# A change to a kernel

A Trainium2 kernel in raw Bass. Each change is traced through the code before it is run; then its result is given, and at the end why.

## The inputs

From the reference program:

~~~python
kernel_name = 'mk_flamingo_gated_d1_seqx_r4_a3a7af'
~~~

The reference program's inputs, by name, type and shape:

~~~text
x: float32 [16, 256, 256]
ctx_1024: float32 [16, 256, 256]
g_xattn: float32 [1]
g_ffn: float32 [1]
L0_xattn_wq: float32 [256, 256]
L0_xattn_wk: float32 [256, 256]
L0_xattn_wv: float32 [256, 256]
L0_ffn_Wg: float32 [8, 256]
L0_ffn_W1: float32 [8, 704, 256]
L0_ffn_W2: float32 [8, 704, 256]
L0_ffn_W3: float32 [8, 256, 704]
~~~

## The kernel

This version passes the check below. Parts that the changes do not touch are left out, as marked.

~~~python
from contextlib import ExitStack
import numpy as np
import concourse.bass as bass
from concourse import mybir
ALU = mybir.AluOpType
ACT = mybir.ActivationFunctionType
F32 = mybir.dt.float32
BF16 = mybir.dt.bfloat16
F16 = mybir.dt.float16
I32 = mybir.dt.int32
U32 = mybir.dt.uint32
AX_X = mybir.AxisListType.X
P = 128
EPS = 1e-5
# ... lines 15 to 21 stand in the diff
    T = B * S
    KD = D // P
    KT = S // P
    NT = T // P
    KF = H // P
    HL = H - KF * P
    KH = KF + 1
    KM = 2 * KF + 1
# ... lines 30 to 33 left out
    ROW = D + 16
    W_AT, ID_AT = D, D + E
    RING = 10
    REGION = T + P
    MOE_TILES = (TOP_K * T + E * (P - 1)) // P
    BANK = 512
    ARENA = 6656
    COUNTED = 8
    COUNT_STEP = 13
    ROWS = 3
# ... lines 44 to 49 left out
    AT_STEP = {2: 0, 3: 1, 5: 2, 6: 3, 8: 4, 9: 5, 11: 6, 12: 7, 14: 8, 15: 9}
    AT_PAIR = {0: 10, 1: 11, 2: 12, 3: 13, 4: 14, 5: 15}
    IN_STEPS = len(AT_STEP)
    STEP_OF = {m: n for n, m in AT_STEP.items()}
# ... lines 54 to 56 left out
    assert EARLY * N2 <= TOP_K * S * COUNTED - E * (N2 - 1) and len(AT_PAIR) + 2 <= EARLY
    assert 2 * LATE >= 2 * LATE_PAIRS + SINGLES + E - 1 and PAIRS == 4 * EARLY and EARLY == 8
    PARTS = [(0, 0), (1, 0), (0, 1)]
# ... lines 60 to 65 stand in the diff
    W2_v = W2T.rearrange("(c p) (e h) -> p c e h", p=P, e=E)
    W3_v = W3T[0:KF * P].rearrange("(k p) e d -> p k e d", p=P)
    W3_w = W3T[KF * P:H]
    xs = nc.dram_tensor("rows_by_expert", (E * REGION, ROW), F32, kind="Internal").ap()
    with ExitStack() as ctx:
        def sb(name, shape, dt=F32):
            return ctx.enter_context(nc.sbuf_tensor(name, shape, dt))
        def sem(name):
            return ctx.enter_context(nc.semaphore(name))
        psum = ctx.enter_context(nc.psum_tensor("psum", [P, 8, BANK], F32))
        bank = [psum[:, i, :] for i in range(8)]
        arena = ctx.enter_context(nc.sbuf_tensor("arena", [P, ARENA], F32))
        def carve(at, shape, rows=P):
            n = int(np.prod(shape))
            assert at + n <= ARENA
            names = " ".join("abcd"[:len(shape)])
            flat = arena[0:rows, at:at + n]
            if len(shape) == 1:
                return flat
            return flat.rearrange(f"p ({names}) -> p {names}", **dict(zip("abcd", shape)))
# ... lines 86 to 90 left out
        halves = sb("halves", [P, 3, E], I32)
        w_scale = sb("w_scale", [P, 2], I32)
# ... lines 93 to 101 stand in the diff
        ones_f = sb("ones_f", [P, P])
        before = sb("before", [P, P], BF16)
# ... lines 104 to 107 left out
        token = sb("token", [P, NT], I32)
# ... lines 109 to 114 left out
        xa = sb("xa", [P, RING * KT, D])
        xn2r = sb("xn2r", [P, ROWS, KT, ROW])
        xn2f = carve(0, [KT, D])
        ctx_s = carve(1024, [2, KD, S])
        stats = sb("stats", [P, 2, KT, 6])
        mv1 = sb("mv1", [P, 2, KT, 2])
        mv2 = sb("mv2", [P, 2, KT, 2])
        var_eps = sb("var_eps", [P, 2, 2 * KT])
# ... lines 123 to 138 stand in the diff
        mask = sb("mask", [P, KT, E], BF16)
        seen = sb("seen", [P, 2, 2, E], BF16)
# ... lines 141 to 145 left out
        left = sb("left", [1, E], I32)
# ... lines 147 to 158 left out
        def x_at(m):
            return KT * (m % RING)
# ... lines 161 to 191 left out
        s_const = sem("s_const")
# ... lines 193 to 195 left out
        s_w = sem("s_w")
# ... lines 197 to 199 left out
        s_qk_copied = sem("s_qk_copied")
# ... lines 201 to 204 left out
        s_half = sem("s_half")
        s_scale = sem("s_scale")
        s_hi12 = sem("s_hi12")
# ... lines 208 to 218 stand in the diff
        s_x = [sem(f"s_x_{k}") for k in range(RING)]
        s_ctx = [sem(f"s_ctx{k}") for k in range(2)]
        s_st1 = sem("s_st1")
        s_st2 = sem("s_st2")
        s_mv1 = sem("s_mv1")
        s_mv2 = sem("s_mv2")
# ... lines 225 to 232 stand in the diff
        s_v_copied = sem("s_v_copied")
        s_sc = sem("s_sc")
        s_raw = sem("s_raw")
        s_max = sem("s_max")
        s_exp = sem("s_exp")
        s_pt = sem("s_pt")
        s_pt_copied = sem("s_pt_copied")
# ... lines 240 to 248 stand in the diff
        s_hot = sem("s_hot")
        s_mask = sem("s_mask")
        s_seen1 = sem("s_seen1")
        s_seen = sem("s_seen")
        s_rank = sem("s_rank")
        s_place = sem("s_place")
# ... lines 255 to 257 left out
        s_cnt = sem("s_cnt")
        s_plan = sem("s_plan")
# ... lines 260 to 269 left out
        s_u = sem("s_u")
        s_silu = sem("s_silu")
# ... lines 272 to 274 left out
        s_y = sem("s_y")
        s_y_copied = sem("s_y_copied")
# ... lines 277 to 294 stand in the diff
        ul_ps = flat_ps[HL:P, KF * N2:KH * N2]
        u_ps = flat_ps[:, KH * N2:KM * N2]
        g1_ps = psum[:, 0:2, 0:HB]
        u1_ps = psum[:, 2:4, 0:HB]
# ... lines 299 to 305 stand in the diff
            if pair(i):
                return [(2 * i + h, i, 2 * k4 + h) for h in range(2)]
# ... lines 308 to 312 left out
        def at_least(eng, s, v):
            if v > 0:
                eng.wait_ge(s, v)
        def live(m):
            return 0 <= m < B
        def half_of(m):
# ... lines 319 to 326 stand in the diff
                expert[u] = eng.snap(held[UNROLL - n + u], min_val=0, max_val=E - 1)
        def over_slots(eng, step, take=lambda i, n: None):
# ... lines 329 to 336 left out
        def _(sp):
            def load_x(m):
                if m >= RING:
                    sp.wait_ge(s_xn2, m - RING + 1)
                    sp.wait_ge(s_x2st[m % 2], 16 * ((m - RING) // 2 + 1))
                sp.dma_start(xa[:, x_at(m):x_at(m) + KT, :], x_v[m]).then_inc(s_x[m % RING], 16)
# ... lines 343 to 348 stand in the diff
                    sp.dma_start(w12_in[:, 0], W1_v[:, :, m // 2, :]).then_inc(s_w12[0], 16)
                else:
                    sp.dma_start(w12_in[:, 1, :, 0:HL], W2_v[:, :, m // 2, HM:H]).then_inc(s_w12[1], 16)
                    sp.dma_start(w12_in[:, 1, :, HL:H], W2_v[:, :, m // 2, 0:HM]).then_inc(s_w12[1], 16)
            def load_w3(e):
                at_least(sp, s_lo3, e)
                sp.dma_start(w3_in[:, 0:KF, :], W3_v[:, :, e, :]).then_inc(s_w3, 16)
                for half in range(2):
                    sp.dma_start(w3_in[half * HL:(half + 1) * HL, KF, :], W3_w[:, e, :]).then_inc(s_w3, 16)
# ... lines 358 to 383 stand in the diff
            sp.wait_ge(s_map, 1)
            for k in range(2):
                sp.wait_ge(s_scat[k], 16 * KT * TOP_K * ((COUNTED + 1 - k) // 2))
                sp.wait_ge(s_x2st[k], 16 * 4)
            pad_at = [sp.alloc_register(f"pad_at_{e}") for e in range(E)]
            def pads():
                sp.wait_ge(s_pad_at, 1)
                sp.load(pad_at, pad_i[0:1, :])
                for e in range(E):
                    at = sp.snap(pad_at[e], min_val=e * REGION, max_val=e * REGION + T)
                    sp.dma_start(xs[bass.ds(at, P), :], zrow[:]).then_inc(s_pad, 16)
            def all_rows():
                for k in range(2):
                    sp.wait_ge(s_scat[k], 16 * KT * TOP_K * (B // 2))
                sp.wait_ge(s_pad, 16 * E)
                sp.wait_ge(s_map, 2)
# ... lines 400 to 416 left out
        def _(pool):
# ... lines 418 to 474 left out
            def low_rows(m):
                r = m % ROWS
                pool.wait_ge(s_xf, m + 1)
                pool.wait_ge(s_xh, m + 1)
                pool.tensor_copy(xn2r[:, r, :, ID_AT].bitcast(I32), token[:, KT * m:KT * m + KT])
                pool.tensor_tensor(xn2r[:, r, :, D // 2:D].bitcast(F16), xn2f,
                                   xn2r[:, r, :, 0:D // 2].bitcast(F16), ALU.subtract).then_inc(s_xn2, 1)
# ... lines 482 to 490 left out
            def add_rows(i, h):
# ... lines 492 to 497 left out
                pool.indirect_dma_start(
                    out=out[:, :], out_offset=bass.IndirectOffsetOnAxis(ap=id_s[:, t8:t8 + 1], axis=0),
                    in_=y_s[:, t8 % 4, :], in_offset=None, compute_op=ALU.add).then_inc(s_add[t % 2], 16)
            for i in range(SLOTS + 1):
# ... lines 502 to 505 left out
                if i == 1:
                    for k in range(2):
                        pool.wait_ge(s_x2st[k], 16 * (B // 2))
                if i >= 2 and pair(i - 2):
                    add_rows(i - 2, 1)
                if i - 1 in AT_PAIR:
# ... lines 512 to 519 stand in the diff
            act.activation(qk[:], z_ps, ACT.Copy).then_inc(s_qk_copied, 1)
            def gates_of_branches():
                act.wait_ge(s_gate, 32)
                act.activation(tanh_g[:], gates[:], ACT.Tanh).then_inc(s_tanh, 1)
# ... lines 524 to 530 stand in the diff
                for t in range(KT):
# ... lines 532 to 540 stand in the diff
                act.dma_start(out_v[m], xa[:, x_at(m):x_at(m) + KT, :]).then_inc(s_x2st[m % 2], 16)
            def exponents(m):
# ... lines 543 to 547 left out
                ins.then_inc(s_exp, 1)
# ... lines 549 to 562 left out
            def copy_turned(i, k):
                n = N2 if pair(i) else P
                act.wait_ge(s_xt, i + 1)
                act.activation(xg_t[:, k, :, :, 0:n], xt_ps[:, :, :, 0:n], ACT.Copy).then_inc(s_xgt, 1)
            for n in range(-1, B):
                k, e = n % 2, n // 2
                if n == 0:
# ... lines 570 to 580 stand in the diff
                    norm_rows(AT_STEP[n])
                if live(n - 2):
# ... lines 583 to 585 left out
                if live(n):
                    act.wait_ge(s_scale, n + 1)
# ... lines 588 to 596 stand in the diff
                    squares(n + 1)
            held = [act.alloc_register(f"expert_{u}") for u in range(UNROLL)]
            expert = {}
            def gate(i, u):
                act.wait_ge(s_g, i + 1)
                at_least(act, s_hmul, i)
                if pair(i):
                    act.activation(act_g[HL:P, KF * N2:KH * N2], gl_ps, ACT.Silu,
                                   scale=w_unscale[0:HL, 0, bass.ds(expert[u], 1)].bitcast(F32))
                    act.activation(act_g[:, 0:KF * N2], g_ps, ACT.Silu,
                                   scale=w_unscale[:, 0, bass.ds(expert[u], 1)].bitcast(F32)).then_inc(s_silu, 1)
                else:
                    act.activation(act_g[:, 0:H].rearrange("p (b h) -> p b h", b=2), g1_ps, ACT.Silu,
                                   scale=w_unscale[:, 0, bass.ds(expert[u], 1)].bitcast(F32)).then_inc(s_silu, 1)
# ... lines 611 to 617 left out
            def copy_product(i, k4, h):
# ... lines 619 to 623 left out
                act.activation(y_s[:, t8 % 4, :], y_ps[t8 % 2], ACT.Copy, scale=wsum[:, t8:t8 + 1]).then_inc(s_y_copied, 1)
            def moe_step(i, j, k4, u, on):
# ... lines 626 to 634 left out
                if on(i - 2) and pair(i - 2):
# ... lines 636 to 642 stand in the diff
                    high(i, k)
                if at == 0:
                    store_rows(B - 2)
# ... lines 646 to 653 left out
        def _(pe):
# ... lines 655 to 661 left out
            pe.wait_ge(s_const, CONSTS)
            def turn(dst, src, rows, cols, ident=ident):
                for c in range(cols):
# ... lines 665 to 672 stand in the diff
                return ins
# ... lines 674 to 683 stand in the diff
            def values(m):
# ... lines 685 to 707 stand in the diff
            def turn_gathered(i, j, k):
                pe.wait_ge(s_row[k], landed(i, j))
                for half in range(2 if pair(i) else 1):
                    for h in range(2):
                        for c in range(KD):
                            at = h * (D // 2) + c * (P // 2)
                            ins = pe.transpose(xt_ps[:, h, c, half * P:(half + 1) * P],
                                               xg[:, k, half, at:at + P // 2].bitcast(F16), ident16[:])
# ... lines 716 to 773 stand in the diff
                    for q, w_part in enumerate((0, 1)):
                        for c in range(KD):
                            for x_part in range(2 - w_part):
                                ins = pe.matmul(flat_ps[:, j * N2:(j + 1) * N2], w12[w_part][:, c, bass.ds(e * (2 * H) + j * P, P)],
                                                xg_t[:, k, x_part, c, :], start=(q == 0 and c == 0 and x_part == 0),
                                                stop=(q == 1 and c == KD - 1))
                return ins
# ... lines 781 to 807 left out
            expert = {}
# ... lines 809 to 815 left out
            def moe_step(i, j, k4, u, on):
                k = k4 % 2
                at = i
                if on(i):
# ... lines 820 to 822 left out
                    at_least(pe, s_h5, i if pair(i) else PAIRS)
                    pe.wait_ge(s_xgt, i + 1)
# ... lines 825 to 830 stand in the diff
                            pe.wait_ge(s_lo12, 2 * E)
                            to_hidden(range(KF, KH), expert[u], k).then_inc(s_g, 1)
                            values(B - 1)
                        else:
                            to_hidden(range(KH), expert[u], k).then_inc(s_g, 1)
                    else:
                        to_hidden_rows(g1_ps[:, 0, 0:HL], HM, HL, expert[u], k)
                        to_hidden_rows(g1_ps[:, 0, HL:HB], 0, HB - HL, expert[u], k)
# ... lines 839 to 880 stand in the diff
                dve.tensor_scalar(scale_at, half_exp, -float(ONE), 203.0 * ONE, ALU.mult, ALU.add).then_inc(s_s, 1)
            def unscale(dst, half_exp, less):
                return dve.tensor_scalar(dst, half_exp, float(ONE), float((51 - less) * ONE), ALU.mult, ALU.add)
            def centre_router():
                dve.wait_ge(s_wg_sum, 1)
# ... lines 886 to 888 left out
                ins.then_inc(s_wg, 1)
# ... lines 890 to 922 left out
            def high_rows(m):
                k = m % 2
                h = half_of(m)
                dve.wait_ge(s_rstd, rstd_made(m))
                dve.scalar_tensor_tensor(out=shift[:, k, :], in0=mv2[:, k, :, 0], scalar=-1.0, in1=rstd[:, h, 0:KT],
                                         op0=ALU.mult, op1=ALU.mult).then_inc(s_shift, 1)
                if m >= ROWS:
                    dve.wait_ge(s_scat[(m - ROWS) % 2], 16 * KT * TOP_K * ((m - ROWS) // 2 + 1))
                for t in range(KT):
# ... lines 932 to 937 stand in the diff
                dve.tensor_tensor(place[:], rank_ps.rearrange("p (t e) -> p t e", t=KT),
                                  region_of[:].unsqueeze(1).to_broadcast([P, KT, E]), ALU.add).then_inc(s_place, 1)
                dve.wait_ge(s_place, m + 1)
                dve.tensor_tensor(placed[:], hot[:], place[:].unsqueeze(2).to_broadcast([P, KT, TOP_K, E]),
                                  ALU.mult).then_inc(s_placed, 1)
                dve.wait_ge(s_placed, m + 1)
                at_least(dve, s_scat[k], 16 * KT * TOP_K * (m // 2))
                with nc.allow_low_precision(reason="whole numbers below 2 ** 24"):
                    dve.tensor_reduce(slot_i[:, k, :], placed[:].rearrange("p t c e -> p (t c) e"), AX_X,
                                      ALU.add).then_inc(s_slot, 1)
# ... lines 948 to 953 stand in the diff
            def residual(m):
# ... lines 955 to 964 stand in the diff
                dve.wait_ge(s_x2, m + 1)
                at_least(dve, s_mv2, m)
# ... lines 967 to 971 left out
                    ins = dve.bn_aggr(mv2[:, m % 2, t, :], stats[:, 1, t, :])
# ... lines 973 to 985 stand in the diff
                                  iota_e[:].unsqueeze(1).unsqueeze(1).to_broadcast([P, KT, TOP_K, E]),
                                  ALU.is_equal).then_inc(s_hot, 1)
                dve.wait_ge(s_hot, m + 1)
                at_least(dve, s_rank, m)
                dve.tensor_tensor(mask[:], hot[:, :, 0, :], hot[:, :, 1, :], ALU.add).then_inc(s_mask, 1)
                dve.wait_ge(s_mask, m + 1)
                at_least(dve, s_seen, m)
# ... lines 993 to 999 stand in the diff
                dve.tensor_tensor(seen[:, 1 - k, 0, :], seen[:, k, 1, :], mask[:, 1, :], ALU.add).then_inc(s_seen, 1)
            def units():
                dve.wait_ge(s_half, B)
# ... lines 1003 to 1008 left out
                dve.scalar_tensor_tensor(out=unscale_y[:], in0=unscale_y[:], scalar=tanh_g[:, 1:2], in1=h_unit[:, 1, :].bitcast(F32),
                                         op0=ALU.mult, op1=ALU.mult).then_inc(s_unit, 1)
            plan = [0]
            def link(ins):
                plan[0] += 1
                ins.then_inc(s_plan, 1)
                dve.wait_ge(s_plan, plan[0])
            def full_pairs():
                plan[0] += 1
                dve.wait_ge(s_plan, plan[0])
                link(dve.tensor_scalar(ntile[:], cnt_i[:], N2.bit_length() - 1, None, ALU.logical_shift_right))
                dve.tensor_scalar(begin[:, 0:E], ntile[:], -float(N2), float(REGION), ALU.mult, ALU.add)
                link(dve.tensor_tensor(early_upto, upto[0:1], ntile[:].unsqueeze(1).to_broadcast([1, E, E]), ALU.mult))
                link(dve.tensor_reduce(ends[:, 0:E], early_upto, AX_X, ALU.add))
                link(dve.tensor_tensor(early_past, ends[:, 0:E].unsqueeze(1).to_broadcast([1, EARLY, E]),
                                       iota_t[:, 0:EARLY].unsqueeze(2).to_broadcast([1, EARLY, E]), ALU.is_le))
                dve.tensor_tensor(early_gaps, early_past, begin[:, 0:E].unsqueeze(1).to_broadcast([1, EARLY, E]), ALU.mult)
                link(dve.tensor_reduce(early_e, early_past, AX_X, ALU.add))
                dve.tensor_copy(e_i[:, 0:EARLY], early_e)
                link(dve.tensor_reduce(early_row, early_gaps, AX_X, ALU.add))
                link(dve.scalar_tensor_tensor(out=early_row, in0=iota_t[:, 0:EARLY], scalar=float(N2), in1=early_row,
                                              op0=ALU.mult, op1=ALU.add))
                early_rows = row_i[:, 0:2 * EARLY].rearrange("p (n h) -> p n h", h=2)
                dve.tensor_copy(early_rows[:, :, 0], early_row)
                dve.tensor_scalar(early_rows[:, :, 1], early_row, float(P), None, ALU.add).then_inc(s_map, 1)
                link(dve.tensor_tensor(done[:], ends[:, 0:E], ntile[:], ALU.subtract))
                dve.tensor_scalar(done[:], done[:], float(EARLY), None, ALU.min)
                link(dve.tensor_scalar(ends[:, 0:E], ends[:, 0:E], float(EARLY), None, ALU.min))
                link(dve.tensor_tensor(done[:], ends[:, 0:E], done[:], ALU.subtract))
# ... lines 1038 to 1049 left out
            def other_slots():
# ... lines 1051 to 1078 left out
                dve.tensor_scalar(row_i[:, 2 * PAIRS:MOE_TILES], late_row[:, LATE_PAIRS:LATE], begin[:, 0:1], pad_f[:, E - 1:E],
                                  ALU.add, ALU.min)
# ... lines 1081 to 1089 stand in the diff
                if n + 1 in AT_STEP and AT_STEP[n + 1] < n - 1:
                    second_moments(AT_STEP[n + 1])
# ... lines 1092 to 1097 left out
                if n == COUNT_STEP:
                    dve.wait_ge(s_cnt, 1)
                    dve.tensor_scalar(cnt_i[:], cnt_ps[0:1], 0.0, None, ALU.add).then_inc(s_plan, 1)
# ... lines 1101 to 1109 left out
                    lo12(n)
                if live(n - 1):
# ... lines 1112 to 1123 stand in the diff
            expert = {}
            def weights_and_rows(i, j, k4, e):
# ... lines 1126 to 1130 left out
                dve.tensor_scalar(wsum[:, at:at + n].unsqueeze(2), meta[:, k, 0:n, bass.ds(e, 1)], unscale_y[:, bass.ds(e, 1)], None,
                                  ALU.mult).then_inc(s_wsum, 1)
# ... lines 1133 to 1135 left out
                dve.tensor_copy(id_s[:, at:at + n].unsqueeze(2), meta[:, k, 0:n, E:E + 1].bitcast(I32)).then_inc(s_id, 1)
            def mixed(i, e):
                dve.wait_ge(s_silu, i + 1)
# ... lines 1139 to 1141 left out
            def combined(i, e):
                dve.wait_ge(s_u, i + 1)
                if pair(i):
                    dve.scalar_tensor_tensor(out=hid[:, 0:KF * N2], in0=u_ps, scalar=h_unit[:, 0, bass.ds(e, 1)].bitcast(F32),
                                             in1=act_g[:, 0:KF * N2], op0=ALU.mult, op1=ALU.mult).then_inc(s_hmul, 1)
                else:
                    dve.wait_ge(s_silu, i + 1)
# ... lines 1149 to 1151 left out
                    dve.scalar_tensor_tensor(out=hid[:, HL:HL + H].rearrange("p (b h) -> p b h", b=2), in0=u1_ps,
                                             scalar=h_unit[:, 0, bass.ds(e, 1)].bitcast(F32),
                                             in1=act_g[:, 0:H].rearrange("p (b h) -> p b h", b=2),
                                             op0=ALU.mult, op1=ALU.mult).then_inc(s_hmul, 1)
            def low(i, k):
# ... lines 1157 to 1159 left out
                dve.tensor_tensor(hid_p[k][0:HL, KF * n:KH * n], full[HL:P, KF * n:KH * n], hid_p[k][HL:P, KF * n:KH * n], ALU.subtract)
                dve.tensor_tensor(hid_p[k][:, KH * n:KM * n], full[:, 0:KF * n], hid_p[k][:, 0:KF * n], ALU.subtract).then_inc(s_lo, 1)
# ... lines 1162 to 1190 stand in the diff
def kernel(x, ctx_1024, g_xattn, g_ffn, L0_xattn_wq, L0_xattn_wk, L0_xattn_wv, L0_ffn_Wg, L0_ffn_W1, L0_ffn_W2, L0_ffn_W3):
    import concourse.bacc as bacc
    from concourse.bass_utils import run_bass_kernel_spmd
# ... lines 1194 to 1205 stand in the diff
        "W3T": np.transpose(L0_ffn_W3, (2, 0, 1)),
    }
# ... lines 1208 to 1217 left out
~~~

## The check

Each version is built for the chip and then run in the instruction-level simulator with its race detector on. The run must end, and the outputs must be finite and agree with the reference within bounds. A version can fail by a data race, a semaphore race, a deadlock, NaN or inf, wrong values, a read of memory that it has not written, or a refusal by the build. The simulator fills memory that was never written with NaN and refuses most reads of bytes that still belong to an earlier tile.

## Change 1, to the kernel above

~~~diff
--- before.py
+++ after.py
@@ -15,7 +15,7 @@
 TOP_K = 2
 ONE = 1 << 23
 XN_EXP = 11
-def gated_cross_attention_and_experts(nc, x, ctxT, g_xattn, g_ffn, wqT, wkT, wv, WgT, W1T, W2T, W3T, out):
+def gated_cross_attention_and_experts(nc, x, xT, ctxT, g_xattn, g_ffn, wqT, wkT, wv, wvT, WgT, W1T, W2T, W3T, out):
     B, S, D = x.shape
     E = WgT.shape[1]
     H = W3T.shape[0]
@@ -60,6 +60,7 @@
     CONSTS = 2
     UNROLL = 8
     x_v = x.rearrange("b (t p) d -> b p t d", p=P)
+    xT_v = xT.rearrange("b (c p) s -> b p c s", p=P)
     ctx_v = ctxT.rearrange("b (c p) s -> b p c s", p=P)
     out_v = out[0:T].rearrange("(b t p) d -> b p t d", p=P, t=KT)
     W1_v = W1T.rearrange("(c p) (e h) -> p c e h", p=P, e=E)
@@ -93,9 +94,9 @@
         w_unscale = sb("w_unscale", [P, 3, E], I32)
         wq_t = carve(5120, [KD, D])
         wk_t = carve(5632, [KD, D])
-        wv_s = sb("wv_s", [P, KD, D])
+        wv_s = sb("wv_s", [P, KD, D + E])
+        wv_t = carve(0, [KD, D])
         wg_s = sb("wg_s", [P, KD, E])
-        wg_c = sb("wg_c", [P, KD, E])
         qk = sb("qk", [P, KD, D])
         ident = sb("ident", [P, P])
         ident16 = sb("ident16", [P, P], F16)
@@ -123,16 +124,18 @@
         rstd = sb("rstd", [P, 2, 2 * KT])
         shift = sb("shift", [P, 2, KT])
         wq_mean = sb("wq_mean", [P, KD])
-        x_t = carve(3072, [KD, S])
-        z_s = carve(3584, [KD, S])
-        v_s = carve(4096, [2, KT, D])
+        x_t = [carve(3072, [KD, S]), carve(2304, [KD, S])]
+        z_s = carve(3584, [KD, S + E])
+        wg_c = z_s[:, :, S:S + E]
+        v_s = carve(4112, [2, KT, D + E])
         nmax = sb("nmax", [P, KT])
         nbias = sb("nbias", [P, 2, KT])
-        probs = carve(5120, [KT, S])
+        probs = carve(5168, [KT, S])
         sums = sb("sums", [P, 2, KT])
         rsum = sb("rsum", [P, KT])
-        probs_t = carve(5632, [KT, S])
-        x2_t = carve(6144, [KD, S])
+        probs_t = carve(5680, [KT, S])
+        logits = carve(6192, [B, KT, E])
+        x_logits = carve(6448, [2, KT, E])
         top8 = sb("top8", [P, KT, 8])
         idx8 = sb("idx8", [P, KT, 8], U32)
         hot = sb("hot", [P, KT, TOP_K, E])
@@ -208,11 +211,16 @@
         s_hi3 = sem("s_hi3")
         s_lo12 = sem("s_lo12")
         s_lo3 = sem("s_lo3")
+        s_wg_in = sem("s_wg_in")
         s_wg_sum = sem("s_wg_sum")
+        s_wvg = sem("s_wvg")
+        s_wvg_copied = sem("s_wvg_copied")
+        s_xw = sem("s_xw")
         s_wg = sem("s_wg")
         s_pool = sem("s_pool")
         s_x2st = [sem(f"s_x2st{k}") for k in range(2)]
         s_xf = sem("s_xf")
+        s_xt_in = [sem(f"s_xt_in{k}") for k in range(2)]
         s_xh = sem("s_xh")
         s_shift = sem("s_shift")
         s_dummy = sem("s_dummy")
@@ -225,8 +233,6 @@
         s_ve = sem("s_ve")
         s_rstd = sem("s_rstd")
         s_xn2 = sem("s_xn2")
-        s_t1 = sem("s_t1")
-        s_t1_copied = sem("s_t1_copied")
         s_z = sem("s_z")
         s_z_copied = sem("s_z_copied")
         s_v = sem("s_v")
@@ -240,9 +246,6 @@
         s_rsum = sem("s_rsum")
         s_pv = sem("s_pv")
         s_x2 = sem("s_x2")
-        s_t2 = sem("s_t2")
-        s_t2_copied = sem("s_t2_copied")
-        s_rt = sem("s_rt")
         s_rcopy = sem("s_rcopy")
         s_top = sem("s_top")
         s_idx = sem("s_idx")
@@ -277,18 +280,19 @@
         s_wsum = sem("s_wsum")
         s_id = sem("s_id")
         s_add = [sem(f"s_add{k}") for k in range(2)]
-        t1_ps = bank[0].rearrange("p (c s) -> p c s", c=KD)
+        pt_ps = bank[0].rearrange("p (t s) -> p t s", t=KT)
         z_ps = bank[1].rearrange("p (c s) -> p c s", c=KD)
-        v_ps = bank[2].rearrange("p (t d) -> p t d", t=KT)
-        sc_ps = bank[3].rearrange("p (t s) -> p t s", t=KT)
-        pt_ps = bank[4].rearrange("p (t s) -> p t s", t=KT)
-        o_ps = bank[5].rearrange("p (t d) -> p t d", t=KT)
-        t2_ps = bank[6].rearrange("p (c s) -> p c s", c=KD)
-        rt_ps = bank[7][:, 0:KT * E]
-        rank_ps = bank[7][:, 64:64 + KT * E]
-        cnt_ps = bank[7][:, 128:128 + E]
-        ssq_ps = bank[7][:, 192:194]
+        v_ps = psum[:, 2:4, 0:D + E]
+        sc_ps = psum[:, 4:6, 0:S]
+        xw_ps = psum[:, 4:6, S:S + E]
+        sc_and_xw_ps = psum[:, 4:6, 0:S + E]
+        last_pt_ps = bank[5].rearrange("p (t s) -> p t s", t=KT)
+        o_ps = psum[:, 6:8, 0:D + E]
+        rank_ps = bank[7][:, 320:320 + KT * E]
+        cnt_ps = bank[7][:, 384:384 + E]
+        ssq_ps = bank[7][:, 448:450]
         wg_sum_ps = bank[6][:, 0:E]
+        wvg_ps = bank[0][:, 0:KD * E].rearrange("p (c e) -> p c e", c=KD)
         flat_ps = psum[:].rearrange("p a b -> p (a b)")
         g_ps = flat_ps[:, 0:KF * N2]
         gl_ps = flat_ps[0:HL, KF * N2:KH * N2]
@@ -299,7 +303,6 @@
         ht_ps = flat_ps[:, 4 * BANK:4 * BANK + KH * P]
         xt_ps = bank[0].bitcast(F16).rearrange("p (h c s) -> p h c s", h=2, c=KD)
         y_ps = [bank[6][:, h * D:(h + 1) * D] for h in range(2)]
-        x10_ps = bank[1].rearrange("p (c s) -> p c s", c=KD)
         def pair(i):
             return i < PAIRS
         def tiles(i, k4):
@@ -319,8 +322,6 @@
             return (STEP_OF[m] + 1) % 2 if m < IN_STEPS else (m + 1) % 2
         def rstd_made(m):
             return STEP_OF[m] + 1 if m < IN_STEPS else B + 1 + m - IN_STEPS
-        def alone(m):
-            return m >= IN_STEPS or STEP_OF[m] - 1 not in AT_STEP
         def take_experts(eng, held, expert, i, n):
             eng.load(held[UNROLL - n:], e_i[0:1, bass.ds(i, n)])
             for u in range(n):
@@ -343,6 +344,9 @@
             def load_ctx(m):
                 at_least(sp, s_v, m - 1)
                 sp.dma_start(ctx_s[:, m % 2], ctx_v[m]).then_inc(s_ctx[m % 2], 16)
+            def load_xt(m):
+                at_least(sp, s_sc, m - 1)
+                sp.dma_start(x_t[m % 2], xT_v[m]).then_inc(s_xt_in[m % 2], 16)
             def load_w12(m):
                 at_least(sp, s_lo12, m - 1)
                 if m % 2 == 0:
@@ -358,26 +362,30 @@
             sp.dma_start(wq_t, wqT.rearrange("(c p) d -> p c d", p=P)).then_inc(s_wq, 16)
             sp.dma_start(wk_t, wkT.rearrange("(c p) d -> p c d", p=P)).then_inc(s_wk, 16)
             load_ctx(0)
+            sp.dma_start(wg_s[:], WgT.rearrange("(c p) e -> p c e", p=P)).then_inc(s_wg_in, 16)
+            load_xt(0)
+            load_w12(0)
+            sp.dma_start(wv_t, wvT.rearrange("(c p) d -> p c d", p=P)).then_inc(s_w, 16)
+            sp.dma_start(wv_s[:, :, 0:D], wv.rearrange("(c p) d -> p c d", p=P)).then_inc(s_w, 16)
             load_x(0)
-            sp.dma_start(wv_s[:], wv.rearrange("(c p) d -> p c d", p=P)).then_inc(s_w, 16)
-            load_x(1)
-            sp.dma_start(wg_s[:], WgT.rearrange("(c p) e -> p c e", p=P)).then_inc(s_w, 16)
             with nc.allow_non_contiguous_dma(reason="one gate to every partition"):
                 sp.dma_start(gates[:, 0:1], g_xattn.rearrange("(a n) -> a n", a=1).to_broadcast([P, 1])).then_inc(s_gate, 16)
                 sp.dma_start(gates[:, 1:2], g_ffn.rearrange("(a n) -> a n", a=1).to_broadcast([P, 1])).then_inc(s_gate, 16)
-            load_w12(0)
+            load_w12(1)
+            load_x(1)
             load_ctx(1)
+            load_xt(1)
+            load_w3(0)
             load_x(2)
             sp.wait_ge(s_const, CONSTS)
             sp.dma_start(out[T:T + P, :], zrow[:, 0:D]).then_inc(s_dummy, 16)
             load_x(3)
-            load_w3(0)
-            load_w12(1)
             for m in range(B):
                 if live(m + 4):
                     load_x(m + 4)
                 if live(m + 2):
                     load_ctx(m + 2)
+                    load_xt(m + 2)
                     load_w12(m + 2)
                 if m % 2 == 1 and live(m + 1):
                     load_w3((m + 1) // 2)
@@ -512,8 +520,6 @@
                     scatter(AT_PAIR[i - 1])
                 if i >= 1:
                     add_rows(i - 1, 0)
-                if i in AT_PAIR:
-                    low_rows(AT_PAIR[i])
         @block.scalar
         def _(act):
             act.wait_ge(s_qk, 1)
@@ -524,7 +530,7 @@
                 act.wait_ge(s_tanh, 1)
             def copy_probs(m):
                 act.wait_ge(s_pt, m + 1)
-                act.activation(probs_t, pt_ps, ACT.Copy).then_inc(s_pt_copied, 1)
+                act.activation(probs_t, pt_ps if m < B - 1 else last_pt_ps, ACT.Copy).then_inc(s_pt_copied, 1)
             def norm_rows(m):
                 act.wait_ge(s_shift, m + 1)
                 at_least(act, s_xn2, m)
@@ -532,9 +538,6 @@
                     ins = act.activation(xn2f[:, t, :], xa[:, x_at(m) + t, :], ACT.Identity,
                                          scale=rstd[:, half_of(m), t:t + 1], bias=shift[:, m % 2, t:t + 1])
                 ins.then_inc(s_xf, 1)
-            def copy_rows(m, at=t2_ps):
-                act.wait_ge(s_t2, m + 1)
-                act.activation(x2_t, at, ACT.Copy).then_inc(s_t2_copied, 1)
             def store_rows(m):
                 act.wait_ge(s_x2, m + 1)
                 at_least(act, s_x2st[m % 2], 16 * (m // 2))
@@ -570,11 +573,12 @@
                     gates_of_branches()
                 if live(n):
                     act.wait_ge(s_z, n + 1)
-                    act.activation(z_s, z_ps, ACT.Copy).then_inc(s_z_copied, 1)
+                    act.activation(z_s[:, :, 0:S], z_ps, ACT.Copy).then_inc(s_z_copied, 1)
+                    if n == 0:
+                        act.wait_ge(s_wvg, 1)
+                        act.activation(wv_s[:, :, D:D + E], wvg_ps, ACT.Copy).then_inc(s_wvg_copied, 1)
                     act.wait_ge(s_v, n + 1)
                     act.activation(v_s[:, k], v_ps, ACT.Copy, scale=tanh_g[:, 0:1]).then_inc(s_v_copied, 1)
-                if n in AT_STEP:
-                    copy_rows(AT_STEP[n])
                 if live(n - 1):
                     copy_probs(n - 1)
                 if n in AT_STEP:
@@ -588,9 +592,6 @@
                     act.activation(w12[0][:, :, n * H:(n + 1) * H], w12_in[:, k], ACT.Copy,
                                    scale=w_scale[:, 0:1].bitcast(F32)).then_inc(s_hi12, 1)
                     exponents(n)
-                if live(n + 1):
-                    act.wait_ge(s_t1, n + 2)
-                    act.activation(x_t, t1_ps, ACT.Copy).then_inc(s_t1_copied, 1)
                 if live(n) and k == 1 and n < B - 1:
                     high3(e)
                 if live(n + 1):
@@ -636,7 +637,6 @@
                     copy_product(i - 2, (k4 - 2) % 4, 1)
                 if at in AT_PAIR:
                     norm_rows(AT_PAIR[at])
-                    copy_rows(AT_PAIR[at], x10_ps)
                 if i >= 0 and on(i + 1):
                     copy_turned(i + 1, 1 - k)
                 if on(i) and pair(i):
@@ -665,8 +665,8 @@
                     for t in range(rows):
                         ins = pe.transpose(dst[:, c, t * P:(t + 1) * P], src[:, t, c * P:(c + 1) * P], ident[:])
                 return ins
-            def product(dst, left, right):
-                for t in range(2):
+            def product(dst, left, right, tiles=(0, 1)):
+                for t in tiles:
                     for c in range(2):
                         ins = pe.matmul(dst[:, t, :], left[:, c, t * P:(t + 1) * P], right[:, c, :],
                                         start=(c == 0), stop=(c == 1))
@@ -674,10 +674,11 @@
             def turn_probs(m):
                 pe.wait_ge(s_exp, m + 1)
                 at_least(pe, s_pt_copied, m)
-                turn(pt_ps, probs, KT, KT).then_inc(s_pt, 1)
+                turn(pt_ps if m < B - 1 else last_pt_ps, probs, KT, KT).then_inc(s_pt, 1)
             def rank(m):
                 pe.wait_ge(s_rcopy, m + 1)
                 pe.wait_ge(s_seen1, m + 1)
+                at_least(pe, s_place, m)
                 pe.matmul(rank_ps, before[:], mask[:].rearrange("p t e -> p (t e)"), start=True, stop=False)
                 pe.matmul(rank_ps, ones[:], seen[:, m % 2].rearrange("p t e -> p (t e)"),
                           start=False, stop=True).then_inc(s_rank, 1)
@@ -685,23 +686,13 @@
                 pe.wait_ge(s_pt_copied, m + 1)
                 pe.wait_ge(s_v_copied, m + 1)
                 at_least(pe, s_x2, m)
-                product(o_ps, probs_t, v_s[:, m % 2]).then_inc(s_pv, 1)
-            def turn_rows(m, to=t2_ps):
-                pe.wait_ge(s_x2, m + 1)
-                at_least(pe, s_t2_copied, m)
-                turn(to, xa[:, x_at(m):x_at(m) + KT, :], KT, KD).then_inc(s_t2, 1)
-            def router(m):
-                pe.wait_ge(s_t2_copied, m + 1)
-                at_least(pe, s_rcopy, m)
-                at_least(pe, s_place, m - (not alone(m)))
-                if m < IN_STEPS:
-                    pe.wait_ge(s_half, STEP_OF[m] + 1)
-                pe.wait_ge(s_wg, 1)
-                for t in range(KT):
-                    for c in range(KD):
-                        ins = pe.matmul(rt_ps[:, t * E:(t + 1) * E], x2_t[:, c, t * P:(t + 1) * P], wg_c[:, c, :],
-                                        start=(c == 0), stop=(c == KD - 1))
-                ins.then_inc(s_rt, 1)
+                product(o_ps, probs_t, v_s[:, m % 2], tiles=(0,))
+                pe.wait_ge(s_half, min(m + 2, B))
+                if m in AT_STEP:
+                    pe.wait_ge(s_place, AT_STEP[m] + 1)
+                if m + 1 == COUNT_STEP:
+                    pe.wait_ge(s_plan, 1)
+                product(o_ps, probs_t, v_s[:, m % 2], tiles=(1,)).then_inc(s_pv, 1)
             def count(m):
                 pe.wait_ge(s_seen, m)
                 pe.matmul(cnt_ps, ones[:], seen[:, m % 2, 0, :], start=True, stop=True).then_inc(s_cnt, 1)
@@ -716,58 +707,49 @@
                 ins.then_inc(s_xt, 1)
             def weight_sum(u):
                 pe.wait_ge(s_sq, u + 1)
-                at_least(pe, s_half, u)
-                if u - 1 in AT_STEP:
-                    pe.wait_ge(s_rcopy, AT_STEP[u - 1] + 1)
-                if u - 2 in AT_STEP:
-                    pe.wait_ge(s_place, AT_STEP[u - 2] + 1)
-                if u == COUNT_STEP + 1:
-                    pe.wait_ge(s_plan, 1)
+                at_least(pe, s_x2, u - 1)
                 w = 1 + u % 2
                 pe.matmul(ssq_ps[:, 0:w], ones_f[:], ssq[:, 0:w], start=True, stop=True).then_inc(s_ssq, 1)
-            for n in range(-1, B):
+            pe.wait_ge(s_wg_in, 16)
+            for c in range(KD):
+                ins = pe.matmul(wg_sum_ps, ones_f[:], wg_s[:, c, :], start=(c == 0), stop=(c == KD - 1))
+            ins.then_inc(s_wg_sum, 1)
+            for n in range(B):
                 k = n % 2
-                if live(n):
-                    if n == 0:
-                        pe.wait_ge(s_qk_copied, 1)
-                    pe.wait_ge(s_ctx[k], 16 * (n // 2) + 16)
-                    at_least(pe, s_z_copied, n)
-                    product(z_ps, qk, ctx_s[:, k]).then_inc(s_z, 1)
-                    at_least(pe, s_v_copied, n)
-                    if n == 0:
-                        pe.wait_ge(s_w, 32)
-                    product(v_ps, ctx_s[:, k], wv_s).then_inc(s_v, 1)
                 if n == 0:
-                    for c in range(KD):
-                        ins = pe.matmul(wg_sum_ps, ones_f[:], wg_s[:, c, :], start=(c == 0), stop=(c == KD - 1))
-                    ins.then_inc(s_wg_sum, 1)
-                if n in AT_STEP:
-                    turn_rows(AT_STEP[n])
+                    pe.wait_ge(s_qk_copied, 1)
+                pe.wait_ge(s_ctx[k], 16 * (n // 2) + 16)
+                at_least(pe, s_z_copied, n)
+                product(z_ps, qk, ctx_s[:, k]).then_inc(s_z, 1)
+                if n == 0:
+                    pe.wait_ge(s_w, 32)
+                    pe.wait_ge(s_wg, 1)
+                    for i in range(KD):
+                        for c in range(KD):
+                            ins = pe.matmul(wvg_ps[:, i, :], wv_t[:, c, i * P:(i + 1) * P], wg_c[:, c, :],
+                                            start=(c == 0), stop=(c == KD - 1))
+                    ins.then_inc(s_wvg, 1)
+                    pe.wait_ge(s_wvg_copied, 1)
+                at_least(pe, s_v_copied, n)
+                product(v_ps, ctx_s[:, k], wv_s).then_inc(s_v, 1)
                 if live(n - 1):
                     turn_probs(n - 1)
-                if live(n):
-                    weight_sum(n)
-                    pe.wait_ge(s_z_copied, n + 1)
-                    pe.wait_ge(s_t1_copied, n + 1)
-                    product(sc_ps, x_t, z_s).then_inc(s_sc, 1)
-                if n in AT_STEP:
-                    router(AT_STEP[n])
-                if live(n):
-                    pe.wait_ge(s_half, n + 1)
                 if n - 1 in AT_STEP:
+                    pe.wait_ge(s_x2, n - 1)
                     rank(AT_STEP[n - 1])
                 if n == COUNT_STEP:
                     count(COUNTED)
+                weight_sum(n)
+                pe.wait_ge(s_z_copied, n + 1)
+                pe.wait_ge(s_xt_in[k], 16 * (n // 2) + 16)
+                at_least(pe, s_exp, n)
+                at_least(pe, s_xw, n)
+                product(sc_and_xw_ps, x_t[k], z_s).then_inc(s_sc, 1)
                 if n == B - 1:
-                    pe.wait_ge(s_t1_copied, B)
+                    pe.wait_ge(s_pt_copied, B - 1)
                     turn_gathered(0, 0, 0)
                 if live(n - 1):
                     values(n - 1)
-                if live(n + 1):
-                    m = n + 1
-                    pe.wait_ge(s_x[m % RING], 16 * (m // RING) + 16)
-                    at_least(pe, s_t1_copied, m)
-                    turn(t1_ps, xa[:, x_at(m):x_at(m) + KT, :], KT, KD).then_inc(s_t1, 1)
             pe.wait_ge(s_map, 1)
             def to_hidden(chunks, e, k):
                 for j in chunks:
@@ -825,6 +807,8 @@
                     if pair(i):
                         if at == 0:
                             to_hidden(range(4), expert[u], k)
+                            pe.wait_ge(s_x2, B - 1)
+                            rank(IN_STEPS - 1)
                             turn_probs(B - 1)
                             pe.wait_ge(s_v_copied, B)
                             to_hidden(range(4, KF), expert[u], k)
@@ -839,42 +823,33 @@
                         to_hidden_rows(g1_ps[:, 1, :], HB - HL, HB, expert[u], k).then_inc(s_g, 1)
                 if on(i - 2) and pair(i - 2):
                     to_output(i - 2, (k4 - 2) % 4, 1, expert[u - 2])
-                if at == 0:
-                    rank(IN_STEPS - 1)
-                if at - 1 in AT_PAIR and at > 0:
-                    rank(AT_PAIR[at - 1])
-                    if AT_PAIR[at - 1] == B - 1:
+                if at in AT_PAIR and at > 0:
+                    rank(AT_PAIR[at])
+                    if AT_PAIR[at] == B - 1:
                         count(B)
                 if on(i):
                     at_least(pe, s_hmul, i)
-                    if at == 0:
-                        to_hidden(range(KH, KM - 1), expert[u], k)
-                        pe.wait_ge(s_x2, B)
-                        to_hidden(range(KM - 1, KM), expert[u], k).then_inc(s_u, 1)
-                    elif pair(i):
+                    if pair(i):
                         to_hidden(range(KH, KM), expert[u], k).then_inc(s_u, 1)
                     else:
                         for b in range(2):
                             ins = to_hidden_rows(u1_ps[:, b, :], H + b * HB, HB, expert[u], k)
                         ins.then_inc(s_u, 1)
-                    if at in AT_PAIR:
-                        pe.wait_ge(s_silu, i + 1)
-                        turn_rows(AT_PAIR[at], x10_ps)
                 if i >= 0 and on(i + 1):
                     at_least(pe, s_silu, i + 1)
                     turn_gathered(i + 1, (i + 1) // 2, 1 - k)
+                if at == 0:
+                    pe.wait_ge(s_x2, B)
+                    rank(AT_PAIR[0])
                 if on(i - 1):
                     if at == 1:
                         pe.wait_ge(s_lo3, E)
                     to_output(i - 1, (k4 - 1) % 4, 0, expert[u - 1])
-                if at in AT_PAIR:
-                    router(AT_PAIR[at])
                 if on(i) and not pair(i):
                     turn_hidden(i)
             over_slots(pe, moe_step, take)
         @block.vector
         def _(dve):
-            dve.wait_ge(s_const, CONSTS)
             def scales(half_exp, ssq_at, scale_at, s_h, s_s, n):
                 dve.tensor_scalar(half_exp, ssq_at.bitcast(I32), 24, None, ALU.logical_shift_right).then_inc(s_h, 1)
                 dve.wait_ge(s_h, n + 1)
@@ -932,6 +907,13 @@
                     ins = dve.tensor_scalar(xn2r[:, m % ROWS, t, 0:D // 2].bitcast(F16), xa[:, x_at(m) + t, :], mv2[:, k, t, 0:1],
                                             rstd[:, h, t:t + 1], ALU.subtract, ALU.mult)
                 ins.then_inc(s_xh, 1)
+            def rest_of_rows(m):
+                r = m % ROWS
+                dve.wait_ge(s_xf, m + 1)
+                dve.wait_ge(s_xh, m + 1)
+                dve.tensor_copy(xn2r[:, r, :, ID_AT].bitcast(I32), token[:, KT * m:KT * m + KT])
+                dve.tensor_tensor(xn2r[:, r, :, D // 2:D].bitcast(F16), xn2f,
+                                  xn2r[:, r, :, 0:D // 2].bitcast(F16), ALU.subtract).then_inc(s_xn2, 1)
             def slots(m):
                 k = m % 2
                 dve.wait_ge(s_rank, m + 1)
@@ -948,6 +930,7 @@
             def maxima(m):
                 dve.wait_ge(s_sc, m + 1)
                 dve.tensor_reduce(nmax[:], sc_ps, AX_X, ALU.max, negate=True).then_inc(s_raw, 1)
+                dve.tensor_copy(x_logits[:, m % 2], xw_ps).then_inc(s_xw, 1)
                 dve.wait_ge(s_raw, m + 1)
                 dve.wait_ge(s_rstd, m + 1)
                 dve.tensor_tensor(nbias[:, m % 2, :], nmax[:], rstd[:, 1 - m % 2, KT:2 * KT], ALU.mult).then_inc(s_max, 1)
@@ -955,10 +938,13 @@
                 dve.wait_ge(s_exp, m + 1)
                 dve.reciprocal(rsum[:], sums[:, m % 2, :]).then_inc(s_rsum, 1)
                 dve.wait_ge(s_rsum, m + 1)
+                dve.wait_ge(s_xw, m + 1)
                 dve.wait_ge(s_pv, m + 1)
                 for t in range(KT):
+                    dve.scalar_tensor_tensor(out=logits[:, m, t, :], in0=o_ps[:, t, D:D + E], scalar=rsum[:, t:t + 1],
+                                             in1=x_logits[:, m % 2, t, :], op0=ALU.mult, op1=ALU.add)
                     x2 = xa[:, x_at(m) + t, :]
-                    ins = dve.scalar_tensor_tensor(out=x2, in0=o_ps[:, t, :], scalar=rsum[:, t:t + 1], in1=x2,
+                    ins = dve.scalar_tensor_tensor(out=x2, in0=o_ps[:, t, 0:D], scalar=rsum[:, t:t + 1], in1=x2,
                                                    op0=ALU.mult, op1=ALU.add)
                 ins.then_inc(s_x2, 1)
             def second_moments(m):
@@ -973,13 +959,13 @@
                 ins.then_inc(s_mv2, 1)
             def choose(m):
                 k = m % 2
-                dve.wait_ge(s_rt, m + 1)
+                dve.wait_ge(s_x2, m + 1)
                 for t in range(KT):
-                    ins = dve.max(top8[:, t, :], rt_ps[:, t * E:(t + 1) * E])
+                    ins = dve.max(top8[:, t, :], logits[:, m, t, :])
                 ins.then_inc(s_top, 1)
                 dve.wait_ge(s_top, m + 1)
                 for t in range(KT):
-                    ins = dve.max_index(idx8[:, t, :], top8[:, t, :], rt_ps[:, t * E:(t + 1) * E])
+                    ins = dve.max_index(idx8[:, t, :], top8[:, t, :], logits[:, m, t, :])
                 ins.then_inc(s_idx, 1)
                 dve.wait_ge(s_idx, m + 1)
                 dve.tensor_tensor(hot[:], idx8[:, :, 0:TOP_K].unsqueeze(3).to_broadcast([P, KT, TOP_K, E]),
@@ -993,7 +979,7 @@
                 dve.tensor_tensor(seen[:, k, 1, :], seen[:, k, 0, :], mask[:, 0, :], ALU.add).then_inc(s_seen1, 1)
                 dve.wait_ge(s_rstd, rstd_made(m))
                 for t in range(KT):
-                    ins = dve.scalar_tensor_tensor(out=xn2r[:, m % ROWS, t, W_AT:W_AT + E], in0=rt_ps[:, t * E:(t + 1) * E],
+                    ins = dve.scalar_tensor_tensor(out=xn2r[:, m % ROWS, t, W_AT:W_AT + E], in0=logits[:, m, t, :],
                                                    scalar=rstd[:, half_of(m), t:t + 1], in1=mask[:, t, :], op0=ALU.mult, op1=ALU.mult)
                 ins.then_inc(s_rcopy, 1)
                 dve.wait_ge(s_seen1, m + 1)
@@ -1081,9 +1067,10 @@
                 link(dve.tensor_tensor(late_dead, late_dead, late_row[:, 0:LATE_PAIRS], ALU.add))
                 dve.tensor_scalar(late_rows[:, :, 1], late_dead, second_at[:, 0:1], pad_f[:, E - 1:E], ALU.add, ALU.min).then_inc(s_map, 1)
             centre()
+            dve.wait_ge(s_const, CONSTS)
             for n in range(-2, B):
                 k, e = n % 2, n // 2
-                if n == 0:
+                if n == -1:
                     centre_router()
                 if live(n + 2):
                     first_moments(n + 2)
@@ -1112,12 +1099,12 @@
                     residual(n - 1)
                 if n + 1 in AT_STEP and AT_STEP[n + 1] == n - 1:
                     second_moments(AT_STEP[n + 1])
+                if n == COUNT_STEP + 1:
+                    full_pairs()
                 if live(n) and n < B - 1:
                     lo12(n)
                     if k == 1:
                         lo3(e)
-                if n == COUNT_STEP + 1:
-                    full_pairs()
             second_moments(IN_STEPS)
             lo3(E - 1)
             held = [dve.alloc_register(f"expert_{u}") for u in range(UNROLL)]
@@ -1162,29 +1149,34 @@
             def moe_step(i, j, k4, u, on):
                 k = k4 % 2
                 at = i
-                chosen = at > 0 and at - 1 in AT_PAIR
-                if chosen:
-                    choose(AT_PAIR[at - 1])
+                m = AT_PAIR.get(at, None)
+                if at == 0:
+                    slots(IN_STEPS - 1)
                 if at + 1 in AT_PAIR and at >= 0:
                     second_moments(AT_PAIR[at + 1])
-                if at in AT_PAIR:
-                    high_rows(AT_PAIR[at])
+                if m is not None:
+                    high_rows(m)
+                    choose(m)
                 if on(i):
                     if pair(i):
                         mixed(i, expert[u])
                     weights_and_rows(i, j, k4, expert[u])
                     if at == 0:
                         residual(B - 1)
-                        slots(IN_STEPS - 1)
-                    if chosen:
-                        if AT_PAIR[at - 1] == B - 1:
+                    if m is not None and at > 0:
+                        if m == B - 1:
                             dve.wait_ge(s_cnt, 2)
-                        slots(AT_PAIR[at - 1])
-                        if AT_PAIR[at - 1] == B - 1:
+                        slots(m)
+                        if m == B - 1:
                             pads()
-                            other_slots()
                     combined(i, expert[u])
                     low(i, k)
+                    if m is not None:
+                        if at == 0:
+                            slots(m)
+                        rest_of_rows(m)
+                        if m == B - 1:
+                            other_slots()
             dve.wait_ge(s_unit, 1)
             dve.wait_ge(s_map, 1)
             over_slots(dve, moe_step, lambda i, n: take_experts(dve, held, expert, i, n))
@@ -1194,12 +1186,14 @@
     e, h, d = L0_ffn_W1.shape
     laid = {
         "x": x,
+        "xT": np.transpose(x, (0, 2, 1)),
         "ctxT": np.transpose(ctx_1024, (0, 2, 1)),
         "g_xattn": g_xattn,
         "g_ffn": g_ffn,
         "wqT": np.transpose(L0_xattn_wq),
         "wkT": np.transpose(L0_xattn_wk),
         "wv": L0_xattn_wv,
+        "wvT": np.transpose(L0_xattn_wv),
         "WgT": np.transpose(L0_ffn_Wg),
         "W1T": np.transpose(L0_ffn_W1, (2, 0, 1)).reshape(d, e * h),
         "W2T": np.transpose(L0_ffn_W2, (2, 0, 1)).reshape(d, e * h),
~~~

### Trace

1. The hunks in order.
- Signature, `xT_v`, `laid`: two new DRAM inputs, `xT` and `wvT`.
- Buffers: `wv_s` widened to D+E; `wv_t` at arena 0; `wg_c` becomes the tail of `z_s`; `x_t` doubled; `v_s`, `probs`, `probs_t` moved; `logits`, `x_logits` new; `x2_t` gone.
- Semaphores: `s_wg_in`, `s_wvg`, `s_wvg_copied`, `s_xw`, `s_xt_in` added; `s_t1*`, `s_t2*`, `s_rt` gone.
- PSUM: pt in bank 0, z 1, v 2-3, sc+xw 4-5, o 6-7; rank, cnt and ssq in bank 7 from column 320; last pt in bank 5; wvg in bank 0.
- SP: `load_xt`, new load order. Pool: `low_rows` dropped from the expert phase. ACT: tail copies removed, `wvg` copy added.
- PE: transposes and `router` removed, `values` split, `rank` and `weight_sum` waits changed, slot 0 reordered.
- DVE: `rest_of_rows`, `xw` copy, logits in `residual`, `choose` from SBUF, slot order changed, const wait later.

2. Arena sums. The step tables give B=16; D=S=256, KD=KT=2, E=8. `z_s` 3584+2·264=4112; `v_s` 4112+1056=5168; `probs` to 5680; `probs_t` to 6192; `logits` 16·2·8=256 to 6448; `x_logits` to 6480, under 6656. `x_t[1]` is 2304..2816, clear of `ctx_s` (1024..2048). `v_s` and `probs` overlap `wq_t`, `wk_t`, but ACT writes them after `act.wait_ge(s_qk, 1)`. `wv_t` shares 0..512 with `xn2f`; ACT writes `xn2f` first at n=2, after `act.wait_ge(s_wvg, 1)` at n=0. Other carves are left out. `logits` lies inside the old `x2_t` range, which was live through the same slots.

3. Loads. `load_xt(m)` waits `s_sc` >= m-1, so sc(m-2) has finished with that buffer; `s_xt_in[k]` reaches 16·(n//2)+16. One transfer per semaphore is in flight: load 2 follows sc(0), which waited for load 0. No prologue load has a positive wait before `s_const`. `s_w` collects two loads, and PE waits for 32.

4. Algebra and first writes. `wvg_ps[:, i, :]` sums wv_t slices against `wg_c`, giving wv·wg. `wg_c` is written by `centre_router` at n=-1; PE has `pe.wait_ge(s_wg, 1)` before it reads. The second group's start clears bits in bank 0 only after the first group is complete, so data stay. `wv_s[:, :, D:D+E]` is copied before `product(v_ps...)` through `s_wvg_copied`. `tanh_g` scales all 264 columns of v, so `logits = o·rsum + x·wg_c` is x2·wg_c. Each 264-column product fits one bank. `dve.max` now reads 8 SBUF values.

5. Banks 4-5. The `xw` copy and `maxima` precede the `nbias` instruction on DVE's FIFO; PE waits `s_exp` n and `s_xw` n before sc(n). The exponents body is left out. `last_pt_ps` in bank 5 is written after `s_exp` 16; the u chunks follow `values(B-1)`, which waits `s_pt_copied`. This closes.

6. Bank 7: can `weight_sum(n)` write ssq while DVE reads rank or cnt? PE at n issues rank, count, weight_sum, the last with only `s_sq` and `s_x2` waits. The Skill's PSUM page makes any PE write against a DVE read in one bank × quadrant a collision, disjoint columns included. The DVE lines placing ssq and `slots` are partly left out. The old PE, however, waited `s_half` n+1 before `rank(AT_STEP[n-1])`, and old DVE needed `s_rank` for those slots; the old kernel could run only if DVE read ssq(n) before them, and likewise before the cnt read. That unchanged DVE order makes DVE wait for ssq(n), hence for weight_sum(n) to finish, before it reads rank or cnt. The collision closes.

7. First trips of weight_sum. For u=1, `at_least(pe, s_x2, 0)` emits nothing and `s_half` is no longer waited. Can ssq(0) be overwritten before it is read? PE at n=1 runs `turn_probs(0)` first: it waits `s_exp` 1, and ACT issues `exponents(0)` after `act.wait_ge(s_scale, n + 1)`, which comes after the DVE read of ssq(0). For u=2, `values(0)` waited `s_half` 2. A middle trip, u=13: `s_x2` >= 12 means residual(11) has left bank 7. Closed.

8. `values(m)` tile 1. At m=12 it waits `s_half` 14, `s_place` 8 and `s_plan` 1. The cnt read stands before `residual(n - 1)` in the DVE loop, and no printed line after residual holds `slots`, so nothing waits on its own successor. At m=15: `s_half` 16 and `s_place` 10, from `slots(9)`, now first in DVE slot 0. Its `s_rank` 10 comes from PE's `rank(IN_STEPS - 1)`, ahead of values(15). No cycle.

9. Slot 0 onward. DVE: slots(9), second_moments(11), high_rows(10), choose(10), mixed, residual(15), combined, low, slots(10), rest_of_rows(10). PE: g chunks with rank(9) and turn_probs among them, values(15), u, turn_gathered(1), `s_x2` 16, rank(10). rank(10) needs choose(10) and residual(15), both earlier on DVE; combined needs `s_u`, earlier on PE. Gather 1 could not be behind scatter(10) in the old kernel, since old slots(10) followed mixed(1). In slot 1 rank(11) stands before u and slots(11) before combined. slots(12) needs scatter(10), which Pool issues at i=1 before `add_rows(0, 0)`. Slot 5: `count(B)` follows rank(15), and DVE waits `s_cnt` 2 before slots(15), which also keeps count off the rank read. `hot` is rewritten by choose(m+1) only after slots(m) in DVE order.

10. `s_xn2` now has two incrementing engines. Pool gives 1..10. DVE's first increment follows `s_xf` 11, and ACT's `norm_rows(10)` waits `s_xn2` >= 10 before producing it. The two groups of increments are therefore ordered, and no wait at or below 10 can be met by DVE. `token` was written before Pool's low_rows(9), so the same chain covers DVE's read. Row ids below 2^24 survive the fp32 datapath.

11. Bank 0 reuse: `turn_gathered(0,0,0)` waits `s_pt_copied` 15, the last copy from `pt_ps`. Bank 6: `wg_sum_ps` is read before `s_wg`; `y_ps` is first written in slot 1, after `s_x2` 16. The later `s_const` wait leaves `centre()` unguarded against constants; its body is left out, and no printed line shows it reading one.

12. The riskiest new access is weight_sum's ssq write in bank 7 beside rank and cnt reads. It is closed by the DVE order that the old `pe.wait_ge(s_half, n + 1)` forced, together with the new waits in `values`. The second risk, mixed increments of `s_xn2`, closes through `norm_rows`. What remains open is arena carves that are left out. No fault was found; the forecast is a pass.

Verdict before the run: it passes the check (chance of passing: 77 in 100).

### Result

The version passed the check.

## Why change 1 passed

A near version failed with a data race:

~~~text
PsumBankConflict: PSUM bank conflict (core 0): DVE READ(psum) and the earlier PE WRITE(psum) both use PSUM bank 7, partitions 0-31, and nothing orders them: the earlier instruction is PE instruction #930 and engine DVE is only synchronized with PE instructions through #929.
Prior Instruction I-5804 :  PE Matmult wait:S[s_seen]>=16 out=[dt.float32@psum_set+3968:[[4096, 128], [1, 8]]] in=[dt.bfloat16@seen_set:[[32, 128], [1, 8]], dt.bfloat16@ones_set:[[128, 128], [1, 128]]] start_tensor_calc=True stop_tensor_calc=True tile_size=(128, 128) tile_position=(0, 0)  update:S[s_cnt]++1
[cut]
~~~

From that version to this one:

~~~diff
--- before.py
+++ after.py
@@ -1165,7 +1165,8 @@
                         residual(B - 1)
                     if m is not None and at > 0:
+                        if m == B - 1:
+                            dve.wait_ge(s_cnt, 2)
                         slots(m)
                         if m == B - 1:
-                            dve.wait_ge(s_cnt, 2)
                             pads()
                     combined(i, expert[u])
~~~

The place most easily broken is bank 7 in slot 5. There `rank(15)` writes `rank_ps` (columns 320 to 335) and `count(B)` follows at once, writing `cnt_ps` (columns 384 to 391). The Vector engine reads `rank_ps` in `slots(15)`. Its own wait, `dve.wait_ge(s_rank, m + 1)`, covers only the rank matmuls. `count` waits only for `s_seen` 16, which `choose(15)` supplies before `slots(15)`, so PE is free to run it during that read. In this version `dve.wait_ge(s_cnt, 2)` stands before `slots(m)`, so the count matmul has finished first.

In the near version that wait stood after `slots(m)`. The message names the prior instruction: I-5804, waiting `S[s_seen]>=16`, output at 3968 = 7·512 + 384, which is `cnt_ps`. The Vector engine was synchronized only through PE #929, likely the last rank matmul; count is #930. The reader is not printed by id; it is likely the `place` add in `slots(15)`.

The rule comes from the message and the skill's PSUM page: two engines may not use one bank × quadrant at the same time, disjoint columns included. A chip run of the near version was not run. The kernel before the change also waited for `s_cnt` 2 before its last `slots`.

The trace in hindsight. The forecast was right. Step 9 reached the line that decides it: "DVE waits `s_cnt` 2 before slots(15), which also keeps count off the rank read". Step 12 nevertheless named the `weight_sum` write as the riskiest access and left that line out. Step 6 rests partly on an inference from the old PE order, because the Vector lines that place ssq and `slots` are left out; the pass agrees with it. Steps 2, 5 and 11 left open the other arena carves, the exponents body and the `centre()` body; in the simulator none of them fails. Step 8's values (`s_half` 14, `s_place` 8, then 16 and 10) recount correctly.

To carry over. When a change reorders PSUM reads and waits in code where two matmul results share a bank, check that the reader's wait covers every matmul into that bank × quadrant that may run by then, not only the one whose columns it reads.
